# A change to a kernel

A Trainium2 kernel in Tile for eight cores. Each change is traced through the code before it is run; then its result is given, and at the end why.

## The kernel

This version passes the check below.

~~~python
from concourse import bass, mybir
F32 = mybir.dt.float32
BF16 = mybir.dt.bfloat16
I32 = mybir.dt.int32
ACT = mybir.ActivationFunctionType
ALU = mybir.AluOpType
B = 4
N = 100
D = 320
H = 20
J = 361
JP = 366
CTX = 192
EPS = 1e-5
CH = ((0, 128), (128, 96), (224, 96))
HEAD0 = (0, 8, 14)
NPAIR = (4, 3, 3)
PP = (((0, 0), (0, 1)), ((0, 2), (0, 3)), ((1, 0), (1, 1)), ((1, 2), (2, 0)), ((2, 1), (2, 2)))
JT = (121, 120, 120)
def input_shard_spec():
    b8 = ("core_a", "core_b", "hbm")
    return {"x": (b8, None, None), "ctx_768": (b8, None, None)}
def kernel(tc, ins, outs):
    nc = tc.nc
    out = outs[0]
    P = "L0_xattn_"
    from contextlib import ExitStack
    with ExitStack() as es:
        const = es.enter_context(tc.sbuf_pool(name="const", bufs=1))
        work = es.enter_context(tc.sbuf_pool(name="work", bufs=2))
        ps_s = es.enter_context(tc.psum_pool(name="ps_s", bufs=2))
        ps_o = es.enter_context(tc.psum_pool(name="ps_o", bufs=2))
        ps_m = es.enter_context(tc.psum_pool(name="ps_m", bufs=2))
        x0 = const.tile([N, B, D], BF16, name="x0")
        xv = ins["x"][:, :, :].rearrange("b n d -> n b d")
        vec = const.tile([32, D], BF16, name="vec")
        w = {}
        def load_w(key, bias=None):
            t = const.tile([128, 3, D], BF16, name="w_" + key)
            src = ins[P + key]
            nc.sync.dma_start(out=t[:, 0, :], in_=src[0:128, :])
            nc.sync.dma_start(out=t[0:96, 1:3, :], in_=src[128:320, :].rearrange("(c p) n -> p c n", p=96))
            if bias is not None:
                nc.gpsimd.dma_start(out=t[96:97, 2, :], in_=ins[P + bias][None, :])
            w[key] = t
        nc.sync.dma_start(out=x0[:, 0:2, :], in_=xv[:, 0:2, :])
        for i, k in enumerate(("n1_g", "n1_b", "n2_g", "n2_b", "n3_g", "n3_b")):
            nc.gpsimd.dma_start(out=vec[i:i + 1, :], in_=ins[P + k][None, :])
        load_w("q1")
        load_w("k1")
        load_w("v1")
        nc.sync.dma_start(out=x0[:, 2:4, :], in_=xv[:, 2:4, :])
        ctx = const.tile([128, B, 3, CTX], BF16, name="ctx")
        nc.vector.memset(ctx[96:128, :, :, :], 0.0)
        nc.sync.dma_start(
            out=ctx[0:120, :, :, :].rearrange("p b t c -> p b (t c)"),
            in_=ins["ctx_768"][:, 0:360, :].rearrange("b (p t) c -> p b (t c)", t=3))
        nc.sync.dma_start(out=ctx[120:121, :, 0, :],
                          in_=ins["ctx_768"][:, 360:361, :].rearrange("b o c -> o b c"))
        wk2 = const.tile([96, 2, D], BF16, name="wk2")
        wv2 = const.tile([96, 2, D], BF16, name="wv2")
        nc.sync.dma_start(out=wk2[:], in_=ins[P + "k2"][:, :].rearrange("(c p) n -> p c n", p=96))
        nc.sync.dma_start(out=wv2[:], in_=ins[P + "v2"][:, :].rearrange("(c p) n -> p c n", p=96))
        load_w("o1_w", "o1_b")
        load_w("q2")
        load_w("o2_w", "o2_b")
        w1 = const.tile([128, 3, 2560], BF16, name="w1")
        nc.sync.dma_start(out=w1[:, 0, :], in_=ins[P + "ff_w1"][0:128, :])
        nc.sync.dma_start(out=w1[0:96, 1:3, :],
                          in_=ins[P + "ff_w1"][128:320, :].rearrange("(c p) n -> p c n", p=96))
        nc.gpsimd.dma_start(out=w1[96:97, 2, :], in_=ins[P + "ff_b1"][None, :])
        w2 = const.tile([128, 10, D], BF16, name="w2")
        nc.sync.dma_start(out=w2[:], in_=ins[P + "ff_w2"][:, :].rearrange("(c p) n -> p c n", p=128))
        b2 = const.tile([N, D], BF16, name="b2")
        nc.gpsimd.dma_start(out=b2[:], in_=ins[P + "ff_b2"][None, :].broadcast_to([N, D]))
        ident = const.tile([128, 128], BF16, name="ident")
        nc.vector.memset(ident[:], 0.0)
        nc.gpsimd.affine_select(out=ident[:], in_=ident[:], compare_op=ALU.not_equal, fill=1.0,
                                base=0, pattern=[[-1, 128]], channel_multiplier=1)
        pidx = const.tile([128, 1], I32, name="pidx")
        nc.gpsimd.iota(pidx[:], pattern=[[0, 1]], base=0, channel_multiplier=1)
        par_i = const.tile([128, 1], I32, name="par_i")
        nc.vector.tensor_scalar(par_i[:], pidx[:], 4, 1, op0=ALU.logical_shift_right, op1=ALU.bitwise_and)
        mask = const.tile([128, 2], F32, name="mask")
        nc.vector.tensor_copy(mask[:, 1:2], par_i[:])
        nc.vector.tensor_scalar(mask[:, 0:1], mask[:, 1:2], -1.0, 1.0, op0=ALU.mult, op1=ALU.add)
        mhalf = const.tile([N, 2], F32, name="mhalf")
        nc.vector.memset(mhalf[:], -0.5)
        v1 = [const.tile([128, H, 17], BF16, name=f"v1_{b}") for b in range(B)]
        v2 = [const.tile([128, 3, H, 17], BF16, name=f"v2_{b}") for b in range(B)]
        for b in range(B):
            nc.gpsimd.memset(v1[b][:, :, 16:17], 1.0)
            nc.gpsimd.memset(v2[b][:, :, :, 16:17], 1.0)
        pt = [const.tile([128, 2, 432], BF16, name=f"pt{i}") for i in range(4)]
        for t in pt:
            nc.gpsimd.memset(t[:, :, 400:432], 0.0)
        pt_n = [0]
        gb = const.tile([128, 3, 6], F32, name="gb")
        pv = ps_m.tile([128, 3, 32], BF16, tag="m", name="pv")
        for m, (c0, cn) in enumerate(CH):
            nc.tensor.transpose(pv[0:cn, m, 0:6], vec[0:6, c0:c0 + cn], ident[0:6, 0:6])
        nc.vector.tensor_copy(gb[:, 0, :], pv[:, 0, 0:6])
        nc.vector.tensor_copy(gb[0:96, 1:3, :], pv[0:96, 1:3, 0:6])
        ctxT = const.tile([96, 2, B, JP], BF16, name="ctxT")
        k2T = const.tile([128, 3, B, JP], BF16, name="k2T")
        def ctx_prep(b):
            for c in range(2):
                p = ps_m.tile([128, 512], BF16, tag="m", name="pctx")
                for t in range(3):
                    nc.tensor.transpose(p[0:96, t * 122:(t + 1) * 122],
                                        ctx[0:122, b, t, c * 96:(c + 1) * 96], ident[0:122, 0:122])
                nc.vector.tensor_copy(ctxT[:, c, b, :], p[0:96, 0:JP])
            for m, (c0, cn) in enumerate(CH):
                p = ps_m.tile([128, 512], F32, tag="m", name="pk2")
                for c in range(2):
                    nc.tensor.matmul(p[0:cn, 0:JP], wk2[:, c, c0:c0 + cn], ctxT[:, c, b, :],
                                     start=c == 0, stop=c == 1)
                nc.vector.tensor_copy(k2T[0:cn, m, b, :], p[0:cn, 0:JP])
            for t in range(3):
                p = ps_m.tile([128, 512], F32, tag="m", name="pv2")
                for c in range(2):
                    nc.tensor.matmul(p[0:122, 0:D], ctxT[:, c, b, t * 122:(t + 1) * 122], wv2[:, c, :],
                                     start=c == 0, stop=c == 1)
                nc.scalar.copy(v2[b][0:121, t, :, 0:16],
                               p[0:121, 0:D].rearrange("p (h d) -> p h d", h=H))
        def ln_T(xs, hT, li, ones):
            mv = work.tile([N, 2, 2], F32, name="mv")
            for i in range(2):
                st = work.tile([N, 6], F32, name="st")
                nc.vector.bn_stats(st[:], xs[i])
                nc.vector.bn_aggr(mv[:, i, :], st[:])
            ve = work.tile([N, 2], F32, name="ve")
            nc.vector.tensor_scalar(ve[:], mv[:, :, 1], EPS, None, op0=ALU.add)
            rs = work.tile([N, 2], F32, name="rs")
            nc.gpsimd.tensor_tensor(rs[:], ve[:], mhalf[:], op=ALU.pow)
            p = ps_m.tile([128, 3, 256], BF16, tag="m", name="pln")
            for i in range(2):
                z = work.tile([N, D], BF16, name="z")
                nc.vector.tensor_scalar(z[:], xs[i], mv[:, i, 0:1], rs[:, i:i + 1],
                                        op0=ALU.subtract, op1=ALU.mult)
                for m, (c0, cn) in enumerate(CH):
                    nc.tensor.transpose(p[0:cn, m, i * N:(i + 1) * N], z[:, c0:c0 + cn], ident[0:N, 0:N])
            for m, (c0, cn) in enumerate(CH):
                nc.vector.tensor_scalar(hT[0:cn, m, :], p[0:cn, m, 0:200],
                                        gb[0:cn, m, 2 * li:2 * li + 1], gb[0:cn, m, 2 * li + 1:2 * li + 2],
                                        op0=ALU.mult, op1=ALU.add)
        def q_proj(wq, hT, qp):
            for m, (c0, cn) in enumerate(CH):
                p = ps_m.tile([128, 512], F32, tag="m", name="pq")
                for k, (_, kn) in enumerate(CH):
                    nc.tensor.matmul(p[0:cn, 0:200], wq[0:kn, k, c0:c0 + cn], hT[0:kn, k, :],
                                     start=k == 0, stop=k == 2)
                for par in range(2):
                    nc.vector.tensor_scalar(qp[0:cn, m, :, par, :],
                                            p[0:cn, 0:200].rearrange("p (b n) -> p b n", b=2),
                                            mask[0:cn, par:par + 1], None, op0=ALU.mult)
        def scores(units, kT, nj, qp, vsel, po):
            started = set()
            for pairs, blocks in units:
                s = ps_s.tile([128, 2, 512], F32, tag="s", name="s")
                for t, (m, g) in enumerate(pairs):
                    for i, (b, j0, jn, _) in enumerate(blocks):
                        nc.tensor.matmul(s[0:nj, t, i * 200:(i + 1) * 200],
                                         kT(m, b, g, j0), qp[32 * g:32 * g + 32, m, b, :, :].rearrange("p a n -> p (a n)"),
                                         start=True, stop=True, tile_position=(32 * g, 0))
                pe = pt[pt_n[0] % len(pt)]
                pt_n[0] += 1
                nc.scalar.activation(pe[0:nj, :, 0:400], s[0:nj, :, 0:400], ACT.Exp, scale=0.25)
                for i, (b, j0, jn, vt) in enumerate(blocks):
                    for t, (m, g) in enumerate(pairs):
                        for par in range(2):
                            h = HEAD0[m] + 2 * g + par
                            o = i * 200 + par * 100
                            nc.tensor.matmul(po[b][:, h * 17:h * 17 + 17], pe[0:jn, t, o:o + 128], vt[0:jn, h, :],
                                             start=b not in started, stop=True, skip_group_check=True)
                            started.add(b)
        def attn_out(po, wo, aT, res, xout):
            p = ps_m.tile([128, 3, 256], BF16, tag="m", name="pat")
            for i in range(2):
                ov = po[i][0:N, 0:340].rearrange("p (h e) -> p h e", e=17)
                r = work.tile([N, H], F32, name="r")
                nc.vector.reciprocal(r[:], ov[:, :, 16])
                a = work.tile([N, H, 16], BF16, name="a")
                nc.vector.tensor_tensor(a[:], ov[:, :, 0:16], r[:].unsqueeze(2).broadcast_to([N, H, 16]), op=ALU.mult)
                af = a[:].rearrange("p h e -> p (h e)")
                for m, (c0, cn) in enumerate(CH):
                    nc.tensor.transpose(p[0:cn, m, i * N:(i + 1) * N], af[:, c0:c0 + cn], ident[0:N, 0:N])
            nc.vector.tensor_copy(aT[:, 0, :], p[:, 0, 0:200])
            nc.vector.tensor_copy(aT[0:96, 1:3, :], p[0:96, 1:3, 0:200])
            for i in range(2):
                q = ps_m.tile([128, 512], F32, tag="m", name="po_")
                for k, kn in enumerate((128, 96, 97)):
                    nc.tensor.matmul(q[0:N, 0:D], aT[0:kn, k, i * N:(i + 1) * N], wo[0:kn, k, :],
                                     start=k == 0, stop=k == 2)
                nc.vector.tensor_tensor(xout[:, i, :], q[0:N, 0:D], res[i], op=ALU.add)
        every = const.tile([N, 8, B, D], BF16, name="every")
        mine = const.tile([N, B, D], BF16, name="mine")
        G = range(2)
        h1T = [const.tile([128, 3, 200], BF16, name=f"h1T{g}") for g in G]
        h2T = [const.tile([128, 3, 200], BF16, name=f"h2T{g}") for g in G]
        h3T = [const.tile([128, 3, 200], BF16, name=f"h3T{g}") for g in G]
        a1T = [const.tile([128, 3, 200], BF16, name=f"a1T{g}") for g in G]
        a2T = [const.tile([128, 3, 200], BF16, name=f"a2T{g}") for g in G]
        for g in G:
            for t in (h3T[g], a1T[g], a2T[g]):
                nc.gpsimd.memset(t[96:97, 2, :], 1.0)
        k1T = [const.tile([128, 3, 200], BF16, name=f"k1T{g}") for g in G]
        q1p = [const.tile([128, 3, 2, 2, N], BF16, name=f"q1p{g}") for g in G]
        q2p = [const.tile([128, 3, 2, 2, N], BF16, name=f"q2p{g}") for g in G]
        x1 = [const.tile([N, 2, D], F32, name=f"x1_{g}") for g in G]
        x2 = [const.tile([N, 2, D], F32, name=f"x2_{g}") for g in G]
        x3 = [const.tile([N, 2, D], F32, name=f"x3_{g}") for g in G]
        ffT = [const.tile([128, 10, 200], BF16, name=f"ffT{g}") for g in G]
        def self_attn(g):
            ln_T([x0[:, 2 * g, :], x0[:, 2 * g + 1, :]], h1T[g], 0, False)
            q_proj(w["q1"], h1T[g], q1p[g])
            for m, (c0, cn) in enumerate(CH):
                p = ps_m.tile([128, 512], F32, tag="m", name="pk")
                for k, (_, kn) in enumerate(CH):
                    nc.tensor.matmul(p[0:cn, 0:200], w["k1"][0:kn, k, c0:c0 + cn], h1T[g][0:kn, k, :],
                                     start=k == 0, stop=k == 2)
                nc.vector.tensor_copy(k1T[g][0:cn, m, :], p[0:cn, 0:200])
            for i in range(2):
                p = ps_m.tile([128, 512], F32, tag="m", name="pv1")
                for k, (_, kn) in enumerate(CH):
                    nc.tensor.matmul(p[0:N, 0:D], h1T[g][0:kn, k, i * N:(i + 1) * N], w["v1"][0:kn, k, :],
                                     start=k == 0, stop=k == 2)
                nc.scalar.copy(v1[2 * g + i][0:N, :, 0:16], p[0:N, 0:D].rearrange("p (h d) -> p h d", h=H))
            po = [ps_o.tile([128, 512], F32, tag="o", name=f"o{i}") for i in range(2)]
            units = [(pp, [(i, 0, N, v1[2 * g + i]) for i in range(2)]) for pp in PP]
            scores(units, lambda m, b, rg, j0: k1T[g][32 * rg:32 * rg + 32, m, b * N:(b + 1) * N], N, q1p[g], None, po)
            attn_out(po, w["o1_w"], a1T[g], [x0[:, 2 * g + i, :] for i in range(2)], x1[g])
        def cross_q(g):
            ln_T([x1[g][:, i, :] for i in range(2)], h2T[g], 1, False)
            q_proj(w["q2"], h2T[g], q2p[g])
        def cross_attn(g):
            po = [ps_o.tile([128, 512], F32, tag="o", name=f"o{i}") for i in range(2)]
            units = []
            for kk in range(3):
                blocks = []
                for idx in (2 * kk, 2 * kk + 1):
                    b, t = divmod(idx, 3)
                    blocks.append((b, t * 122, JT[t], v2[2 * g + b][:, t]))
                for pp in PP:
                    units.append((pp, blocks))
            scores(units, lambda m, b, rg, j0: k2T[32 * rg:32 * rg + 32, m, 2 * g + b, j0:j0 + 121],
                   121, q2p[g], None, po)
            attn_out(po, w["o2_w"], a2T[g], [x1[g][:, i, :] for i in range(2)], x2[g])
        def ffn(g):
            ln_T([x2[g][:, i, :] for i in range(2)], h3T[g], 2, True)
            for i in range(2):
                nc.gpsimd.tensor_tensor(x3[g][:, i, :], x2[g][:, i, :], b2[:], op=ALU.add)
            for mt in range(5):
                p = ps_s.tile([128, 2, 512], F32, tag="s", name="pff")
                for ag in (1, 0):
                    for u in range(2):
                        c0 = ag * 1280 + (2 * mt + u) * 128
                        for k, kn in enumerate((128, 96, 97)):
                            nc.tensor.matmul(p[:, ag, u * 200:(u + 1) * 200], w1[0:kn, k, c0:c0 + 128], h3T[g][0:kn, k, :],
                                             start=k == 0, stop=k == 2)
                ge = work.tile([128, 400], BF16, name="ge")
                nc.scalar.activation(ge[:], p[:, 1, 0:400], ACT.Gelu)
                nc.vector.tensor_tensor(ffT[g][:, 2 * mt:2 * mt + 2, :].rearrange("p u n -> p (u n)"), p[:, 0, 0:400], ge[:], op=ALU.mult)
            for i in range(2):
                p = ps_m.tile([128, 512], F32, tag="m", name="py")
                for k in range(10):
                    nc.tensor.matmul(p[0:N, 0:D], ffT[g][:, k, i * N:(i + 1) * N], w2[:, k, :],
                                     start=k == 0, stop=k == 9)
                nc.vector.tensor_tensor(mine[:, 2 * g + i, :], p[0:N, 0:D], x3[g][:, i, :], op=ALU.add)
        self_attn(0)
        self_attn(1)
        cross_q(0)
        for b in range(B):
            ctx_prep(b)
        cross_attn(0)
        cross_q(1)
        cross_attn(1)
        ffn(0)
        ffn(1)
        with tc.collective(replica_groups=[list(range(8))], shared_outs=[every[:]], sems=1) as cc:
            (recv,) = cc.sems
            inc = cc.remote_dma_broadcast_einops(
                every[:].rearrange("p r b d -> p r (b d)"), mine[:].rearrange("p b d -> p (b d)"),
                remote_sem=recv, repeat="R p f -> S p R f")
            cc.wait_inc(recv, inc, acquire=[every[:]])
        for r in range(8):
            eng = nc.sync if r % 2 == 0 else nc.scalar
            eng.dma_start(out=out[4 * r:4 * r + 4, :, :].rearrange("b n d -> n b d"), in_=every[:, r])
~~~

## The check

Each version is built for the chip and then run in the instruction-level simulator with its race detector on. The run must end, and the outputs must be finite and agree with the reference within bounds. A version can fail by a data race, a semaphore race, a deadlock, NaN or inf, wrong values, a read of memory that it has not written, or a refusal by the build. The simulator fills memory that was never written with NaN and refuses most reads of bytes that still belong to an earlier tile. Tile gives a tile its slot at its first write; tiles of one tag take their slots in the order in which the code first writes them, while other ready work may be reordered; a deadlock over slots is found when the kernel is built.

## Change 1, to the kernel above

~~~diff
--- before.py
+++ after.py
@@ -1,22 +1,30 @@
+from contextlib import ExitStack
 from concourse import bass, mybir
 F32 = mybir.dt.float32
 BF16 = mybir.dt.bfloat16
 I32 = mybir.dt.int32
 ACT = mybir.ActivationFunctionType
 ALU = mybir.AluOpType
+ENG = mybir.EngineType
 B = 4
 N = 100
 D = 320
+DP = 384
 H = 20
-J = 361
 JP = 366
 CTX = 192
 EPS = 1e-5
-CH = ((0, 128), (128, 96), (224, 96))
-HEAD0 = (0, 8, 14)
-NPAIR = (4, 3, 3)
-PP = (((0, 0), (0, 1)), ((0, 2), (0, 3)), ((1, 0), (1, 1)), ((1, 2), (2, 0)), ((2, 1), (2, 2)))
 JT = (121, 120, 120)
+U_SELF = (
+    ((0, ((0, 0), (1, 0))), (1, ((0, 0), (1, 0)))),
+    ((2, ((0, 0), (1, 0))), (3, ((0, 0), (1, 0)))),
+    ((0, ((2, 0),)), (1, ((2, 0),))),
+)
+_BL = [(m, t) for m in range(3) for t in range(3)]
+U_CROSS = tuple(
+    ((ga, tuple(bl[i:i + 2])), (ga + 1, tuple(bl[i:i + 2])))
+    for ga, bl in ((0, _BL), (2, _BL[:6])) for i in range(0, len(bl), 2)
+)
 def input_shard_spec():
     b8 = ("core_a", "core_b", "hbm")
     return {"x": (b8, None, None), "ctx_768": (b8, None, None)}
@@ -24,55 +32,52 @@
     nc = tc.nc
     out = outs[0]
     P = "L0_xattn_"
-    from contextlib import ExitStack
     with ExitStack() as es:
         const = es.enter_context(tc.sbuf_pool(name="const", bufs=1))
-        work = es.enter_context(tc.sbuf_pool(name="work", bufs=2))
+        work = es.enter_context(tc.sbuf_pool(name="work", bufs=3))
         ps_s = es.enter_context(tc.psum_pool(name="ps_s", bufs=2))
         ps_o = es.enter_context(tc.psum_pool(name="ps_o", bufs=2))
         ps_m = es.enter_context(tc.psum_pool(name="ps_m", bufs=2))
+        es.enter_context(tc.manual_schedule(engines={ENG.Activation}))
         x0 = const.tile([N, B, D], BF16, name="x0")
         xv = ins["x"][:, :, :].rearrange("b n d -> n b d")
-        vec = const.tile([32, D], BF16, name="vec")
+        vec = const.tile([32, DP], BF16, name="vec")
         w = {}
-        def load_w(key, bias=None):
-            t = const.tile([128, 3, D], BF16, name="w_" + key)
+        def load_w(eng, key, n=D):
+            t = const.tile([128, 3, max(n, DP)], BF16, name="w_" + key)
             src = ins[P + key]
-            nc.sync.dma_start(out=t[:, 0, :], in_=src[0:128, :])
-            nc.sync.dma_start(out=t[0:96, 1:3, :], in_=src[128:320, :].rearrange("(c p) n -> p c n", p=96))
-            if bias is not None:
-                nc.gpsimd.dma_start(out=t[96:97, 2, :], in_=ins[P + bias][None, :])
+            eng.dma_start(out=t[:, 0:2, 0:n], in_=src[0:256, :].rearrange("(c p) n -> p c n", p=128))
+            eng.dma_start(out=t[0:64, 2, 0:n], in_=src[256:320, :])
             w[key] = t
+        nc.gpsimd.memset(vec[:, :], 0.0)
         nc.sync.dma_start(out=x0[:, 0:2, :], in_=xv[:, 0:2, :])
         for i, k in enumerate(("n1_g", "n1_b", "n2_g", "n2_b", "n3_g", "n3_b")):
-            nc.gpsimd.dma_start(out=vec[i:i + 1, :], in_=ins[P + k][None, :])
-        load_w("q1")
-        load_w("k1")
-        load_w("v1")
+            (nc.sync if i < 2 else nc.gpsimd).dma_start(out=vec[i:i + 1, 0:D], in_=ins[P + k][None, :])
+        ctx = const.tile([128, B, 3, CTX], BF16, name="ctx")
+        nc.gpsimd.memset(ctx[96:128, :, :, :], 0.0)
+        load_w(nc.scalar, "q1")
+        load_w(nc.scalar, "k1")
+        load_w(nc.scalar, "v1")
+        cv = ins["ctx_768"]
+        nc.sync.dma_start(
+            out=ctx[0:120, 0:2, :, :].rearrange("p b t c -> p b (t c)"),
+            in_=cv[0:2, 0:360, :].rearrange("b (p t) c -> p b (t c)", t=3))
+        nc.sync.dma_start(out=ctx[120:121, :, 0, :], in_=cv[:, 360:361, :].rearrange("b o c -> o b c"))
+        wk2 = const.tile([96, 2, DP], BF16, name="wk2")
+        wv2 = const.tile([96, 2, D], BF16, name="wv2")
+        nc.sync.dma_start(out=wk2[:, :, 0:D], in_=ins[P + "k2"][:, :].rearrange("(c p) n -> p c n", p=96))
+        nc.sync.dma_start(out=wv2[:], in_=ins[P + "v2"][:, :].rearrange("(c p) n -> p c n", p=96))
         nc.sync.dma_start(out=x0[:, 2:4, :], in_=xv[:, 2:4, :])
-        ctx = const.tile([128, B, 3, CTX], BF16, name="ctx")
-        nc.vector.memset(ctx[96:128, :, :, :], 0.0)
+        load_w(nc.sync, "o1_w")
+        load_w(nc.sync, "q2")
         nc.sync.dma_start(
-            out=ctx[0:120, :, :, :].rearrange("p b t c -> p b (t c)"),
-            in_=ins["ctx_768"][:, 0:360, :].rearrange("b (p t) c -> p b (t c)", t=3))
-        nc.sync.dma_start(out=ctx[120:121, :, 0, :],
-                          in_=ins["ctx_768"][:, 360:361, :].rearrange("b o c -> o b c"))
-        wk2 = const.tile([96, 2, D], BF16, name="wk2")
-        wv2 = const.tile([96, 2, D], BF16, name="wv2")
-        nc.sync.dma_start(out=wk2[:], in_=ins[P + "k2"][:, :].rearrange("(c p) n -> p c n", p=96))
-        nc.sync.dma_start(out=wv2[:], in_=ins[P + "v2"][:, :].rearrange("(c p) n -> p c n", p=96))
-        load_w("o1_w", "o1_b")
-        load_w("q2")
-        load_w("o2_w", "o2_b")
-        w1 = const.tile([128, 3, 2560], BF16, name="w1")
-        nc.sync.dma_start(out=w1[:, 0, :], in_=ins[P + "ff_w1"][0:128, :])
-        nc.sync.dma_start(out=w1[0:96, 1:3, :],
-                          in_=ins[P + "ff_w1"][128:320, :].rearrange("(c p) n -> p c n", p=96))
-        nc.gpsimd.dma_start(out=w1[96:97, 2, :], in_=ins[P + "ff_b1"][None, :])
+            out=ctx[0:120, 2:4, :, :].rearrange("p b t c -> p b (t c)"),
+            in_=cv[2:4, 0:360, :].rearrange("b (p t) c -> p b (t c)", t=3))
+        load_w(nc.sync, "o2_w")
+        load_w(nc.sync, "ff_w1", 2560)
         w2 = const.tile([128, 10, D], BF16, name="w2")
         nc.sync.dma_start(out=w2[:], in_=ins[P + "ff_w2"][:, :].rearrange("(c p) n -> p c n", p=128))
         b2 = const.tile([N, D], BF16, name="b2")
-        nc.gpsimd.dma_start(out=b2[:], in_=ins[P + "ff_b2"][None, :].broadcast_to([N, D]))
         ident = const.tile([128, 128], BF16, name="ident")
         nc.vector.memset(ident[:], 0.0)
         nc.gpsimd.affine_select(out=ident[:], in_=ident[:], compare_op=ALU.not_equal, fill=1.0,
@@ -84,205 +89,228 @@
         mask = const.tile([128, 2], F32, name="mask")
         nc.vector.tensor_copy(mask[:, 1:2], par_i[:])
         nc.vector.tensor_scalar(mask[:, 0:1], mask[:, 1:2], -1.0, 1.0, op0=ALU.mult, op1=ALU.add)
-        mhalf = const.tile([N, 2], F32, name="mhalf")
+        mhalf = const.tile([N, 1], F32, name="mhalf")
         nc.vector.memset(mhalf[:], -0.5)
+        wk2p = wk2
+        nc.gpsimd.memset(wk2p[:, :, D:DP], 0.0)
+        for k in ("q1", "k1", "q2"):
+            nc.gpsimd.memset(w[k][:, :, D:DP], 0.0)
+        for k in ("q1", "k1", "v1"):
+            nc.vector.memset(w[k][64:128, 2, :], 0.0)
+        zt = [const.tile([N, DP], BF16, name=f"z{i}") for i in range(4)]
+        at = [const.tile([N, DP], BF16, name=f"a{i}") for i in range(4)]
+        for t in zt + at:
+            nc.gpsimd.memset(t[:, D + 1:DP], 0.0)
+            nc.gpsimd.memset(t[:, D:D + 1], 1.0)
+        for k, bk in (("o1_w", "o1_b"), ("q2", None), ("o2_w", "o2_b"), ("ff_w1", "ff_b1")):
+            nc.gpsimd.memset(w[k][64:128, 2, :], 0.0)
+            if bk is not None:
+                nc.gpsimd.dma_start(out=w[k][64:65, 2, 0:ins[P + bk].shape[0]], in_=ins[P + bk][None, :])
+        nc.gpsimd.dma_start(out=b2[:], in_=ins[P + "ff_b2"][None, :].broadcast_to([N, D]))
+        z_n = [0, 0]
         v1 = [const.tile([128, H, 17], BF16, name=f"v1_{b}") for b in range(B)]
         v2 = [const.tile([128, 3, H, 17], BF16, name=f"v2_{b}") for b in range(B)]
+        pt = [const.tile([128, 2, 432], BF16, name=f"pt{i}") for i in range(4)]
+        for t in pt:
+            nc.gpsimd.memset(t[:, :, 400:432], 0.0)
         for b in range(B):
             nc.gpsimd.memset(v1[b][:, :, 16:17], 1.0)
             nc.gpsimd.memset(v2[b][:, :, :, 16:17], 1.0)
-        pt = [const.tile([128, 2, 432], BF16, name=f"pt{i}") for i in range(4)]
-        for t in pt:
-            nc.gpsimd.memset(t[:, :, 400:432], 0.0)
         pt_n = [0]
-        gb = const.tile([128, 3, 6], F32, name="gb")
-        pv = ps_m.tile([128, 3, 32], BF16, tag="m", name="pv")
-        for m, (c0, cn) in enumerate(CH):
-            nc.tensor.transpose(pv[0:cn, m, 0:6], vec[0:6, c0:c0 + cn], ident[0:6, 0:6])
-        nc.vector.tensor_copy(gb[:, 0, :], pv[:, 0, 0:6])
-        nc.vector.tensor_copy(gb[0:96, 1:3, :], pv[0:96, 1:3, 0:6])
-        ctxT = const.tile([96, 2, B, JP], BF16, name="ctxT")
-        k2T = const.tile([128, 3, B, JP], BF16, name="k2T")
-        def ctx_prep(b):
+        gb = const.tile([128, 3, 8], F32, name="gb")
+        pv = ps_m.tile([128, 3, 8], BF16, tag="m", name="pv")
+        for m in range(3):
+            nc.tensor.transpose(pv[:, m, 0:6], vec[0:6, m * 128:(m + 1) * 128], ident[0:6, 0:6])
+        nc.vector.tensor_copy(gb[:, :, 0:6], pv[:, :, 0:6])
+        ctxT = [const.tile([96, 2, JP], BF16, name=f"ctxT{b}") for b in range(B)]
+        k2T = [const.tile([128, 3, JP], BF16, name=f"k2T{b}") for b in range(B)]
+        every = [const.tile([N, 8, D], BF16, name=f"every{b}") for b in range(B)]
+        mine = [const.tile([N, D], BF16, name=f"mine{b}") for b in range(B)]
+        def per_b(shape, dt, name):
+            return [const.tile(shape, dt, name=f"{name}{b}") for b in range(B)]
+        hT = [per_b([128, 3, N], BF16, f"h{i}T") for i in range(3)]
+        aT = [per_b([128, 3, N], BF16, f"a{i}T") for i in range(2)]
+        k1T = per_b([128, 3, N], BF16, "k1T")
+        qp = [per_b([128, 3, 2, N], BF16, f"q{i}p") for i in range(2)]
+        x1 = per_b([N, D], F32, "x1_")
+        x2 = per_b([N, D], F32, "x2_")
+        x3 = per_b([N, D], F32, "x3_")
+        ffT = per_b([128, 10, N], BF16, "ffT")
+        xin = [x0[:, b, :] for b in range(B)]
+        def ctx_prep(b, act_v):
             for c in range(2):
                 p = ps_m.tile([128, 512], BF16, tag="m", name="pctx")
                 for t in range(3):
                     nc.tensor.transpose(p[0:96, t * 122:(t + 1) * 122],
                                         ctx[0:122, b, t, c * 96:(c + 1) * 96], ident[0:122, 0:122])
-                nc.vector.tensor_copy(ctxT[:, c, b, :], p[0:96, 0:JP])
-            for m, (c0, cn) in enumerate(CH):
+                nc.vector.tensor_copy(ctxT[b][:, c, :], p[0:96, 0:JP])
+            for m in range(3):
                 p = ps_m.tile([128, 512], F32, tag="m", name="pk2")
                 for c in range(2):
-                    nc.tensor.matmul(p[0:cn, 0:JP], wk2[:, c, c0:c0 + cn], ctxT[:, c, b, :],
+                    nc.tensor.matmul(p[:, 0:JP], wk2[:, c, m * 128:(m + 1) * 128], ctxT[b][:, c, :],
                                      start=c == 0, stop=c == 1)
-                nc.vector.tensor_copy(k2T[0:cn, m, b, :], p[0:cn, 0:JP])
+                nc.vector.tensor_copy(k2T[b][:, m, :], p[:, 0:JP])
             for t in range(3):
                 p = ps_m.tile([128, 512], F32, tag="m", name="pv2")
                 for c in range(2):
-                    nc.tensor.matmul(p[0:122, 0:D], ctxT[:, c, b, t * 122:(t + 1) * 122], wv2[:, c, :],
+                    nc.tensor.matmul(p[0:122, 0:D], ctxT[b][:, c, t * 122:(t + 1) * 122], wv2[:, c, :],
                                      start=c == 0, stop=c == 1)
-                nc.scalar.copy(v2[b][0:121, t, :, 0:16],
-                               p[0:121, 0:D].rearrange("p (h d) -> p h d", h=H))
-        def ln_T(xs, hT, li, ones):
-            mv = work.tile([N, 2, 2], F32, name="mv")
-            for i in range(2):
-                st = work.tile([N, 6], F32, name="st")
-                nc.vector.bn_stats(st[:], xs[i])
-                nc.vector.bn_aggr(mv[:, i, :], st[:])
-            ve = work.tile([N, 2], F32, name="ve")
-            nc.vector.tensor_scalar(ve[:], mv[:, :, 1], EPS, None, op0=ALU.add)
-            rs = work.tile([N, 2], F32, name="rs")
+                o, i = v2[b][0:122, t, :, 0:16], p[0:122, 0:D].rearrange("p (h d) -> p h d", h=H)
+                if act_v:
+                    nc.scalar.copy(o, i)
+                else:
+                    nc.vector.tensor_copy(o, i)
+        def ln_T(x, h, li):
+            st = work.tile([N, 6], F32, name="st")
+            mv = work.tile([N, 2], F32, name="mv")
+            nc.vector.bn_stats(st[:], x)
+            nc.vector.bn_aggr(mv[:], st[:])
+            ve = work.tile([N, 1], F32, name="ve")
+            nc.vector.tensor_scalar(ve[:], mv[:, 1:2], EPS, None, op0=ALU.add)
+            rs = work.tile([N, 1], F32, name="rs")
             nc.gpsimd.tensor_tensor(rs[:], ve[:], mhalf[:], op=ALU.pow)
-            p = ps_m.tile([128, 3, 256], BF16, tag="m", name="pln")
-            for i in range(2):
-                z = work.tile([N, D], BF16, name="z")
-                nc.vector.tensor_scalar(z[:], xs[i], mv[:, i, 0:1], rs[:, i:i + 1],
-                                        op0=ALU.subtract, op1=ALU.mult)
-                for m, (c0, cn) in enumerate(CH):
-                    nc.tensor.transpose(p[0:cn, m, i * N:(i + 1) * N], z[:, c0:c0 + cn], ident[0:N, 0:N])
-            for m, (c0, cn) in enumerate(CH):
-                nc.vector.tensor_scalar(hT[0:cn, m, :], p[0:cn, m, 0:200],
-                                        gb[0:cn, m, 2 * li:2 * li + 1], gb[0:cn, m, 2 * li + 1:2 * li + 2],
-                                        op0=ALU.mult, op1=ALU.add)
-        def q_proj(wq, hT, qp):
-            for m, (c0, cn) in enumerate(CH):
-                p = ps_m.tile([128, 512], F32, tag="m", name="pq")
-                for k, (_, kn) in enumerate(CH):
-                    nc.tensor.matmul(p[0:cn, 0:200], wq[0:kn, k, c0:c0 + cn], hT[0:kn, k, :],
+            z = zt[z_n[0] % 4]
+            z_n[0] += 1
+            nc.vector.tensor_scalar(z[:, 0:D], x, mv[:, 0:1], rs[:], op0=ALU.subtract, op1=ALU.mult)
+            p = ps_m.tile([128, 3, N], BF16, tag="m", name="pln")
+            for m in range(3):
+                nc.tensor.transpose(p[:, m, :], z[:, m * 128:(m + 1) * 128], ident[0:N, 0:N])
+            nc.vector.tensor_scalar(h[:, 0, :], p[:, 0, :], gb[:, 0, 2 * li:2 * li + 1],
+                                    gb[:, 0, 2 * li + 1:2 * li + 2], op0=ALU.mult, op1=ALU.add)
+            nc.vector.tensor_scalar(h[:, 1, :], p[:, 1, :], gb[:, 1, 2 * li:2 * li + 1],
+                                    gb[:, 1, 2 * li + 1:2 * li + 2], op0=ALU.mult, op1=ALU.add)
+            nc.vector.tensor_scalar(h[:, 2, :], p[:, 2, :], gb[:, 2, 2 * li:2 * li + 1],
+                                    gb[:, 2, 2 * li + 1:2 * li + 2], op0=ALU.mult, op1=ALU.add)
+        def proj_T(wt, h):
+            p = ps_m.tile([128, 3, N], F32, tag="m", name="pq")
+            for m in range(3):
+                for k in range(3):
+                    nc.tensor.matmul(p[:, m, :], wt[:, k, m * 128:(m + 1) * 128], h[:, k, :],
                                      start=k == 0, stop=k == 2)
-                for par in range(2):
-                    nc.vector.tensor_scalar(qp[0:cn, m, :, par, :],
-                                            p[0:cn, 0:200].rearrange("p (b n) -> p b n", b=2),
-                                            mask[0:cn, par:par + 1], None, op0=ALU.mult)
-        def scores(units, kT, nj, qp, vsel, po):
-            started = set()
-            for pairs, blocks in units:
+            return p
+        def q_evac(p, q):
+            nc.vector.tensor_tensor(
+                q[:], p[:].unsqueeze(2).broadcast_to([128, 3, 2, N]),
+                mask[:].unsqueeze(1).unsqueeze(3).broadcast_to([128, 3, 2, N]), op=ALU.mult)
+        def scores(units, kT, vt, q, po):
+            first = True
+            nj = 122 if units is U_CROSS else N
+            for unit in units:
                 s = ps_s.tile([128, 2, 512], F32, tag="s", name="s")
-                for t, (m, g) in enumerate(pairs):
-                    for i, (b, j0, jn, _) in enumerate(blocks):
-                        nc.tensor.matmul(s[0:nj, t, i * 200:(i + 1) * 200],
-                                         kT(m, b, g, j0), qp[32 * g:32 * g + 32, m, b, :, :].rearrange("p a n -> p (a n)"),
-                                         start=True, stop=True, tile_position=(32 * g, 0))
+                nb = len(unit[0][1])
+                for i in range(nb):
+                    for t, (g, blocks) in enumerate(unit):
+                        m, j = blocks[i]
+                        nc.tensor.matmul(
+                            s[0:nj, t, i * 200:(i + 1) * 200], kT[32 * g:32 * g + 32, m, j * 122:j * 122 + nj],
+                            q[32 * g:32 * g + 32, m, :, :].rearrange("p a n -> p (a n)"),
+                            start=True, stop=True, tile_position=(32 * g, 0))
                 pe = pt[pt_n[0] % len(pt)]
                 pt_n[0] += 1
-                nc.scalar.activation(pe[0:nj, :, 0:400], s[0:nj, :, 0:400], ACT.Exp, scale=0.25)
-                for i, (b, j0, jn, vt) in enumerate(blocks):
-                    for t, (m, g) in enumerate(pairs):
+                nc.scalar.activation(pe[0:nj, :, 0:200 * nb], s[0:nj, :, 0:200 * nb], ACT.Exp, scale=0.25)
+                for t, (g, blocks) in enumerate(unit):
+                    for i, (m, j) in enumerate(blocks):
+                        jn = JT[j] if units is U_CROSS else N
                         for par in range(2):
-                            h = HEAD0[m] + 2 * g + par
+                            h = 8 * m + 2 * g + par
                             o = i * 200 + par * 100
-                            nc.tensor.matmul(po[b][:, h * 17:h * 17 + 17], pe[0:jn, t, o:o + 128], vt[0:jn, h, :],
-                                             start=b not in started, stop=True, skip_group_check=True)
-                            started.add(b)
-        def attn_out(po, wo, aT, res, xout):
-            p = ps_m.tile([128, 3, 256], BF16, tag="m", name="pat")
-            for i in range(2):
-                ov = po[i][0:N, 0:340].rearrange("p (h e) -> p h e", e=17)
-                r = work.tile([N, H], F32, name="r")
-                nc.vector.reciprocal(r[:], ov[:, :, 16])
-                a = work.tile([N, H, 16], BF16, name="a")
-                nc.vector.tensor_tensor(a[:], ov[:, :, 0:16], r[:].unsqueeze(2).broadcast_to([N, H, 16]), op=ALU.mult)
-                af = a[:].rearrange("p h e -> p (h e)")
-                for m, (c0, cn) in enumerate(CH):
-                    nc.tensor.transpose(p[0:cn, m, i * N:(i + 1) * N], af[:, c0:c0 + cn], ident[0:N, 0:N])
-            nc.vector.tensor_copy(aT[:, 0, :], p[:, 0, 0:200])
-            nc.vector.tensor_copy(aT[0:96, 1:3, :], p[0:96, 1:3, 0:200])
-            for i in range(2):
-                q = ps_m.tile([128, 512], F32, tag="m", name="po_")
-                for k, kn in enumerate((128, 96, 97)):
-                    nc.tensor.matmul(q[0:N, 0:D], aT[0:kn, k, i * N:(i + 1) * N], wo[0:kn, k, :],
-                                     start=k == 0, stop=k == 2)
-                nc.vector.tensor_tensor(xout[:, i, :], q[0:N, 0:D], res[i], op=ALU.add)
-        every = const.tile([N, 8, B, D], BF16, name="every")
-        mine = const.tile([N, B, D], BF16, name="mine")
-        G = range(2)
-        h1T = [const.tile([128, 3, 200], BF16, name=f"h1T{g}") for g in G]
-        h2T = [const.tile([128, 3, 200], BF16, name=f"h2T{g}") for g in G]
-        h3T = [const.tile([128, 3, 200], BF16, name=f"h3T{g}") for g in G]
-        a1T = [const.tile([128, 3, 200], BF16, name=f"a1T{g}") for g in G]
-        a2T = [const.tile([128, 3, 200], BF16, name=f"a2T{g}") for g in G]
-        for g in G:
-            for t in (h3T[g], a1T[g], a2T[g]):
-                nc.gpsimd.memset(t[96:97, 2, :], 1.0)
-        k1T = [const.tile([128, 3, 200], BF16, name=f"k1T{g}") for g in G]
-        q1p = [const.tile([128, 3, 2, 2, N], BF16, name=f"q1p{g}") for g in G]
-        q2p = [const.tile([128, 3, 2, 2, N], BF16, name=f"q2p{g}") for g in G]
-        x1 = [const.tile([N, 2, D], F32, name=f"x1_{g}") for g in G]
-        x2 = [const.tile([N, 2, D], F32, name=f"x2_{g}") for g in G]
-        x3 = [const.tile([N, 2, D], F32, name=f"x3_{g}") for g in G]
-        ffT = [const.tile([128, 10, 200], BF16, name=f"ffT{g}") for g in G]
-        def self_attn(g):
-            ln_T([x0[:, 2 * g, :], x0[:, 2 * g + 1, :]], h1T[g], 0, False)
-            q_proj(w["q1"], h1T[g], q1p[g])
-            for m, (c0, cn) in enumerate(CH):
-                p = ps_m.tile([128, 512], F32, tag="m", name="pk")
-                for k, (_, kn) in enumerate(CH):
-                    nc.tensor.matmul(p[0:cn, 0:200], w["k1"][0:kn, k, c0:c0 + cn], h1T[g][0:kn, k, :],
-                                     start=k == 0, stop=k == 2)
-                nc.vector.tensor_copy(k1T[g][0:cn, m, :], p[0:cn, 0:200])
-            for i in range(2):
-                p = ps_m.tile([128, 512], F32, tag="m", name="pv1")
-                for k, (_, kn) in enumerate(CH):
-                    nc.tensor.matmul(p[0:N, 0:D], h1T[g][0:kn, k, i * N:(i + 1) * N], w["v1"][0:kn, k, :],
-                                     start=k == 0, stop=k == 2)
-                nc.scalar.copy(v1[2 * g + i][0:N, :, 0:16], p[0:N, 0:D].rearrange("p (h d) -> p h d", h=H))
-            po = [ps_o.tile([128, 512], F32, tag="o", name=f"o{i}") for i in range(2)]
-            units = [(pp, [(i, 0, N, v1[2 * g + i]) for i in range(2)]) for pp in PP]
-            scores(units, lambda m, b, rg, j0: k1T[g][32 * rg:32 * rg + 32, m, b * N:(b + 1) * N], N, q1p[g], None, po)
-            attn_out(po, w["o1_w"], a1T[g], [x0[:, 2 * g + i, :] for i in range(2)], x1[g])
-        def cross_q(g):
-            ln_T([x1[g][:, i, :] for i in range(2)], h2T[g], 1, False)
-            q_proj(w["q2"], h2T[g], q2p[g])
-        def cross_attn(g):
-            po = [ps_o.tile([128, 512], F32, tag="o", name=f"o{i}") for i in range(2)]
-            units = []
-            for kk in range(3):
-                blocks = []
-                for idx in (2 * kk, 2 * kk + 1):
-                    b, t = divmod(idx, 3)
-                    blocks.append((b, t * 122, JT[t], v2[2 * g + b][:, t]))
-                for pp in PP:
-                    units.append((pp, blocks))
-            scores(units, lambda m, b, rg, j0: k2T[32 * rg:32 * rg + 32, m, 2 * g + b, j0:j0 + 121],
-                   121, q2p[g], None, po)
-            attn_out(po, w["o2_w"], a2T[g], [x1[g][:, i, :] for i in range(2)], x2[g])
-        def ffn(g):
-            ln_T([x2[g][:, i, :] for i in range(2)], h3T[g], 2, True)
-            for i in range(2):
-                nc.gpsimd.tensor_tensor(x3[g][:, i, :], x2[g][:, i, :], b2[:], op=ALU.add)
-            for mt in range(5):
+                            v = vt[0:jn, j, h, :] if units is U_CROSS else vt[0:jn, h, :]
+                            nc.tensor.matmul(po[:, h * 17:h * 17 + 17], pe[0:jn, t, o:o + 128], v,
+                                             start=first, stop=True, skip_group_check=True)
+                            first = False
+        def attn_out(po, wo, aTt, res, xout):
+            ov = po[0:N, 0:340].rearrange("p (h e) -> p h e", e=17)
+            r = work.tile([N, H], F32, name="r")
+            nc.vector.reciprocal(r[:], ov[:, :, 16])
+            a = at[z_n[1] % 4]
+            z_n[1] += 1
+            nc.vector.tensor_tensor(a[:, 0:D].rearrange("p (h e) -> p h e", e=16), ov[:, :, 0:16],
+                                    r[:].unsqueeze(2).broadcast_to([N, H, 16]), op=ALU.mult)
+            p = ps_m.tile([128, 3, N], BF16, tag="m", name="pat")
+            for m in range(3):
+                nc.tensor.transpose(p[:, m, :], a[:, m * 128:(m + 1) * 128], ident[0:N, 0:N])
+            nc.vector.tensor_copy(aTt[:], p[:])
+            q = ps_m.tile([128, 512], F32, tag="m", name="po_")
+            for k in range(3):
+                nc.tensor.matmul(q[0:N, 0:D], aTt[:, k, :], wo[:, k, 0:D], start=k == 0, stop=k == 2)
+            nc.vector.tensor_tensor(xout, q[0:N, 0:D], res, op=ALU.add)
+        def S1(b):
+            h = hT[0][b]
+            ln_T(xin[b], h, 0)
+            q_evac(proj_T(w["q1"], h), qp[0][b])
+            p = proj_T(w["k1"], h)
+            nc.vector.tensor_copy(k1T[b][:], p[:])
+            p = ps_m.tile([128, 512], F32, tag="m", name="pv1")
+            for k in range(3):
+                nc.tensor.matmul(p[0:N, 0:D], h[:, k, :], w["v1"][:, k, 0:D], start=k == 0, stop=k == 2)
+            nc.scalar.copy(v1[b][0:N, :, 0:16], p[0:N, 0:D].rearrange("p (h d) -> p h d", h=H))
+        def A1(b):
+            po = ps_o.tile([128, 512], F32, tag="o", name="o")
+            scores(U_SELF, k1T[b], v1[b], qp[0][b], po)
+            return po
+        def O1(b, po):
+            attn_out(po, w["o1_w"], aT[0][b], xin[b], x1[b][:])
+            ln_T(x1[b][:], hT[1][b], 1)
+            q_evac(proj_T(w["q2"], hT[1][b]), qp[1][b])
+        def A2(b):
+            po = ps_o.tile([128, 512], F32, tag="o", name="o")
+            scores(U_CROSS, k2T[b], v2[b], qp[1][b], po)
+            return po
+        def O2(b, po):
+            attn_out(po, w["o2_w"], aT[1][b], x1[b][:], x2[b][:])
+            ln_T(x2[b][:], hT[2][b], 2)
+            nc.vector.memset(hT[2][b][64:65, 2, :], 1.0)
+            nc.gpsimd.tensor_tensor(x3[b][:], x2[b][:], b2[:], op=ALU.add)
+        def F(b):
+            for half in range(2):
                 p = ps_s.tile([128, 2, 512], F32, tag="s", name="pff")
                 for ag in (1, 0):
-                    for u in range(2):
-                        c0 = ag * 1280 + (2 * mt + u) * 128
-                        for k, kn in enumerate((128, 96, 97)):
-                            nc.tensor.matmul(p[:, ag, u * 200:(u + 1) * 200], w1[0:kn, k, c0:c0 + 128], h3T[g][0:kn, k, :],
+                    for u in range(5):
+                        c0 = ag * 1280 + (5 * half + u) * 128
+                        for k in range(3):
+                            nc.tensor.matmul(p[:, ag, u * N:(u + 1) * N], w["ff_w1"][:, k, c0:c0 + 128], hT[2][b][:, k, :],
                                              start=k == 0, stop=k == 2)
-                ge = work.tile([128, 400], BF16, name="ge")
-                nc.scalar.activation(ge[:], p[:, 1, 0:400], ACT.Gelu)
-                nc.vector.tensor_tensor(ffT[g][:, 2 * mt:2 * mt + 2, :].rearrange("p u n -> p (u n)"), p[:, 0, 0:400], ge[:], op=ALU.mult)
-            for i in range(2):
-                p = ps_m.tile([128, 512], F32, tag="m", name="py")
-                for k in range(10):
-                    nc.tensor.matmul(p[0:N, 0:D], ffT[g][:, k, i * N:(i + 1) * N], w2[:, k, :],
-                                     start=k == 0, stop=k == 9)
-                nc.vector.tensor_tensor(mine[:, 2 * g + i, :], p[0:N, 0:D], x3[g][:, i, :], op=ALU.add)
-        self_attn(0)
-        self_attn(1)
-        cross_q(0)
+                ge = work.tile([128, 500], BF16, name="ge")
+                nc.scalar.activation(ge[:], p[:, 1, 0:500], ACT.Gelu)
+                nc.vector.tensor_tensor(ffT[b][:, 5 * half:5 * half + 5, :].rearrange("p u n -> p (u n)"),
+                                        p[:, 0, 0:500], ge[:], op=ALU.mult)
+            p = ps_m.tile([128, 512], F32, tag="m", name="py")
+            for k in range(10):
+                nc.tensor.matmul(p[0:N, 0:D], ffT[b][:, k, :], w2[:, k, :], start=k == 0, stop=k == 9)
+            nc.vector.tensor_tensor(mine[b][:], p[0:N, 0:D], x3[b][:], op=ALU.add)
+        S1(0)
+        S1(1)
+        oa0 = A1(0)
+        oa1 = A1(1)
+        O1(0, oa0)
+        ctx_prep(0, True)
+        O1(1, oa1)
+        S1(2)
+        ob0 = A2(0)
+        ctx_prep(1, False)
+        S1(3)
+        oa2 = A1(2)
+        O2(0, ob0)
+        ob1 = A2(1)
+        O1(2, oa2)
+        oa3 = A1(3)
+        ctx_prep(2, False)
+        O2(1, ob1)
+        ob2 = A2(2)
+        O1(3, oa3)
+        ctx_prep(3, False)
+        F(0)
+        F(1)
+        ob3 = A2(3)
+        O2(2, ob2)
+        O2(3, ob3)
+        F(2)
+        F(3)
+        with tc.collective(replica_groups=[list(range(8))], shared_outs=[e[:] for e in every], sems=B) as cc:
+            for b in range(B):
+                inc = cc.remote_dma_broadcast_einops(
+                    every[b][:], mine[b][:], remote_sem=cc.sems[b], repeat="R p f -> S p R f")
+                cc.wait_inc(cc.sems[b], inc, acquire=[every[b][:]])
         for b in range(B):
-            ctx_prep(b)
-        cross_attn(0)
-        cross_q(1)
-        cross_attn(1)
-        ffn(0)
-        ffn(1)
-        with tc.collective(replica_groups=[list(range(8))], shared_outs=[every[:]], sems=1) as cc:
-            (recv,) = cc.sems
-            inc = cc.remote_dma_broadcast_einops(
-                every[:].rearrange("p r b d -> p r (b d)"), mine[:].rearrange("p b d -> p (b d)"),
-                remote_sem=recv, repeat="R p f -> S p R f")
-            cc.wait_inc(recv, inc, acquire=[every[:]])
-        for r in range(8):
-            eng = nc.sync if r % 2 == 0 else nc.scalar
-            eng.dma_start(out=out[4 * r:4 * r + 4, :, :].rearrange("b n d -> n b d"), in_=every[:, r])
+            eng = nc.sync if b % 2 == 0 else nc.scalar
+            eng.dma_start(out=out[:, :, :].rearrange("(r b) n d -> b n r d", b=B)[b], in_=every[b][:])
~~~

### Trace

1. The hunks in order.
   - Header: `DP = 384`, `U_SELF`, `U_CROSS`; `CH`, `HEAD0`, `PP` go. Chunks become 128, 128, 64.
   - Pools: `work` has 3 bufs; `manual_schedule` on Activation.
   - Loads: `load_w` takes an engine and writes k 0:2 on 128 rows and k=2 on rows 0:64. `vec` is 384 wide and zeroed, with two rows loaded on `nc.sync`. `ctx` loads in halves.
   - Padding memsets: `wk2`, `w[...]`, `zt`, `at`. Biases go to row 64.
   - `gb`, `ctxT`, `k2T`, `every`, `mine` and the activations become per-b tiles.
   - `ctx_prep` evacuates 122 rows, on ACT or DVE. `ln_T`, `proj_T`, `q_evac`, `scores` and `attn_out` handle one b at a time.
   - `F` uses two halves of five chunks. The phase order is new.
   - Collective: four broadcasts on four semaphores, then four stores.

2. Header: are all heads covered? h = 8m + 2g + par. For m=0 and 1, g runs 0..3, giving 0..15. For m=2, g is 0 or 1, giving 16..19. `U_SELF` has units of 4, 4 and 2 blocks, 10 head pairs. `U_CROSS` with ga=0 has nine blocks in five units (2,2,2,2,1) and with ga=2 six blocks in three units, so 18 + 12 = 30 = 10 pairs × 3 tiles. Covered.

3. PSUM banks. `s` is [128,2,512] F32, two banks, times 2 bufs makes 4; `o` adds 2 and `m` adds 2: 8 in all. `proj_T` writes 3·100·4 = 1200 bytes, one bank; `pff` uses 500 of 512 columns per bank. These fit.

4. Row tiles sharing a bank? In a unit t=0 always has g=ga and t=1 has g=ga+1, and t picks the bank. Each bank of one `s` tile therefore sees a single row tile. The next use of that slot follows the `Exp` that read it. The Trainium skill (PSUM) warns about two row tiles in one bank; that does not happen inside a unit.

5. Zero regions. In `proj_T` each m finishes k=0..2 before the next `start`, so a cleared bit belongs to a finished group. In `F` each u does likewise. In `scores`, `start=first` clears the whole `po` bank once; M=128 covers all quadrants. Later heads find clear bits and overwrite, and later j blocks accumulate. Closed.

6. Padding: who writes what the full 128-row matmuls read? For q1, k1 and q2 the columns 320:384 are memset on all rows, and rows 64:128 of k=2 are memset for q1, k1, v1, o1_w, q2, o2_w and ff_w1. v1 and o1_w are read only on 0:320. `wk2p` is the same tile as `wk2`, with 320:384 memset. `z` and `a` columns 320 and 321:384 are written by the `zt + at` loop. All bytes have writers.

7. Bias row. `a` column 320 is 1, so `aT` row 64 of chunk 2 is 1 and meets `o1_b` in row 64. For LN, `vec` is zero past 320, so `gb` is 0 there and `h` rows 64..127 are 0. Then `nc.vector.memset(hT[2][b][64:65, 2, :], 1.0)` follows the LN writes and precedes the `F` reads of the same tile, which Tile orders. Closed.

8. Loads on `nc.sync` for `n1_g` and `n1_b`: is a cast involved? The Trainium skill (DMA) allows casts only from GpSimd. The vectors' dtype is not printed. `x` and the weights already go to BF16 tiles on sync, which suggests BF16 inputs. This stays a small open point.

9. Context. Rows 96:128 of `ctx` are zeroed first, then 0:120 and row 120 at t=0 are loaded. Transposes read 0:122, so every element has a writer. `k2T` is filled on all 366 columns; j·122+122 ends at 366. `v2` row 121 is finite and `vt[0:jn]` stops at 121. Closed.

10. `q_evac`: one input from PSUM, one from SBUF, with three free dims each. The skill's `s3s3d3_tt` allows three-dim patterns, so the operand form looks legal.

11. `pt` buffers: who writes what the value matmul reads? The lines are `nc.gpsimd.memset(t[:, :, 400:432], 0.0)`, then `nc.scalar.activation(pe[0:nj, :, 0:200 * nb], ...)`, then a read of `pe[0:jn, t, o:o + 128]`. With nb=2 the offsets o are 0, 100, 200, 300 and the last read is 300:428, covered by 0:400 plus 400:432. With nb=1, o is 0 and 100, and the last read is 100:228. The write then covers only 0:200. Who writes 200:228?

12. Rotation by hand. `A1(0)` is the first user: unit 0 takes pt0 (nb=2), unit 1 takes pt1 (nb=2), unit 2 takes pt2 with nb=1. pt2 was previously touched only by the memset of 400:432. Its columns 200:228 in both t planes have no writer. The par=1 matmuls for heads 17 and 19 read `pt2[0:100, t, 100:228]`, 28 columns of which were never written.

13. Does another write come earlier? `A1(1)` takes pt3 (nb=2), pt0 (nb=2), pt1 (nb=1); pt1 has old finite values by then. pt2 is next taken by unit 0 of `A2(0)`, counter 6, after the read. The two t planes are equal in this, and the tiles are `const` with nothing else writing them. So the read precedes any write on every schedule. In the passing kernel every unit had two blocks, so 0:400 was always filled; the single-block unit is new.

14. Does it reach the output? Columns 200:228 are output rows 100..127 of `po`, and `attn_out` reads only `po[0:N]`. The values used would be right, but the check fails a read of unwritten memory in itself.

15. Later single-block units: unit 4 of `U_CROSS` reuses the buffer of unit 0, four back, which wrote 0:400 on 122 rows; jn is at most 121. Only the first self pass is affected.

16. Slots and ACT order. Live `o` tiles go oa0, oa1; then `O1(0)` and `O1(1)` free both before ob0; ob0 with oa2; ob1 with oa2; oa3 with ob1; ob2 with oa3; ob3 with ob2. Never three. The program order itself is executable, so an in-order Activation queue closes no cycle.

17. Collective: each `every[b]` has its own semaphore and its own `acquire`, and the stores read the acquired tile. No increment is shared. Store view `(r b) n d` with b=4 indexes row 4r+b, matching core order.

18. Weighing: the certain fault on every schedule is the unwritten `pt2[..., 200:228]` read in the third unit of `A1(0)`. It comes well before the collective. The dtype of `n1_g` is a minor build risk. The fault could be reported as the NaN it carries rather than as the read, or go unseen because the rows are discarded; the read of unwritten memory is the forecast.

Verdict before the run: it reads memory that it has not written, or goes out of bounds (chance of passing: 14 in 100).

### Result

The version read memory that it had not written, or went out of bounds.

~~~text
concourse.bass_interp.WorkerFailure: Worker process crashed during simulation: 1 (exit code 1), 2 (exit code 1), 3 (exit code 1), 4 (exit code 1), 5 (exit code 1), 6 (exit code 1), 7 (exit code 1), 8 (exit code 1)
Worker 1 raised RuntimeError: Attempt to read data for sbuf tensor pt2_218 (id: 43) accessed memory that's partially uninitialized
(The other workers' errors are in this exception's `raised`, and on stderr.)
~~~

## Trying a fix

Steps 11 to 13 found it: `pt2_218` is the tile `pt2` of the third unit of `A1(0)`, "partially uninitialized" at columns 200:228. The pad memset must supply them for every rotation, so widening its one line mends all four buffers.

~~~diff
--- before.py
+++ after.py
@@ -113,5 +113,5 @@
         pt = [const.tile([128, 2, 432], BF16, name=f"pt{i}") for i in range(4)]
         for t in pt:
-            nc.gpsimd.memset(t[:, :, 400:432], 0.0)
+            nc.gpsimd.memset(t[:, :, 200:432], 0.0)
         for b in range(B):
             nc.gpsimd.memset(v1[b][:, :, 16:17], 1.0)
~~~

Columns 200:432 now hold zeros on all rows before any `Exp`, and 0:200 is written by every unit, so each 128-column read has a writer. Two-block units overwrite 200:400 after the memset, an overlap that Tile orders. No tile or slot is added. The build had already passed; the remaining risk is a fault after the first self attention, in the cross attention, the feed-forward part or the four broadcasts, where none shows in the code. Chance of passing: 86 in 100.

The patched version passed the check.

The pass confirms the unwritten columns; the patched version was not run on a chip. The patch cures the read with real zeros and keeps the whole change. "For every rotation" is too much: only the first use of `pt2` lacked columns 200:228. "Before any `Exp`" is not assured: the one-block `Exp` on `pt2` writes 0:200, clear of the memset; what Tile orders is the memset before the matmuls that read it.

## Why change 1 failed

The rule comes from the check: every byte of an `nc.tensor.matmul` operand, as here, needs a writer before the read, even one whose product is discarded. In the earlier passing kernel every unit had two blocks, so `Exp` always filled 0:400 and the memset of 400:432 supplied the rest.

On a chip (not run) columns 200:228 become output rows 100 to 127 of `po`, which `attn_out` never reads, so stale data would stay in discarded rows: only the checker objects.

The trace in hindsight. Steps 11 to 13 decided it.

One step is false in part. Step 1 lists `gb` among the tiles that become per-b tiles, but `gb = const.tile([128, 3, 8], F32, name="gb")` stays one tile; only its last dimension grows, from 6 to 8. No later step rests on this. Step 15 stands on a recount: the units of `U_CROSS` hold 2,2,2,2,1 and then 2,2,2 blocks per group, so unit 4 takes the buffer of unit 0.

Step 8 rested on an unprinted dtype; the patched version keeps the same loads, so that doubt is settled for the check. Step 16's slot order and step 17's semaphores also survive there.

To carry over. When a unit may hold fewer blocks than before, compare the columns each variant writes with the fixed-width 128-column slice read afterwards, on each rotating buffer's first use.
